# A change to a kernel

A Trainium2 kernel in Tile. Each change is traced through the code before it is run; then its result is given, and at the end why.

## The inputs

The reference program's inputs, by name, type and shape:

~~~text
x: float32 [128, 64, 128]
ctx_1024: float32 [128, 64, 128]
mask_1xS2_if1: int32 [1, 64]
L0_xattn_ln1_g: float32 [128]
L0_xattn_ln1_b: float32 [128]
L0_xattn_w_qkv: float32 [384, 128]
L0_xattn_w_prj1: float32 [128, 128]
L0_xattn_b_prj1: float32 [128]
L0_xattn_ln2_g: float32 [128]
L0_xattn_ln2_b: float32 [128]
L0_xattn_w_q: float32 [128, 128]
L0_xattn_w_kv: float32 [256, 128]
L0_xattn_w_prj2: float32 [128, 128]
L0_xattn_b_prj2: float32 [128]
L0_xattn_ln3_g: float32 [128]
L0_xattn_ln3_b: float32 [128]
L0_xattn_w_fc1: float32 [512, 128]
L0_xattn_b_fc1: float32 [512]
L0_xattn_w_fc2: float32 [128, 512]
L0_xattn_b_fc2: float32 [128]
L1_xattn_norm_w: float32 [128]
L1_xattn_Wq: float32 [128, 128]
L1_xattn_Wkv: float32 [256, 128]
L1_xattn_Wo: float32 [128, 128]
L2_xattn_Wqkv: float32 [128, 384]
L2_xattn_Wo1: float32 [128, 128]
L2_xattn_bo1: float32 [128]
L2_xattn_g1: float32 [128]
L2_xattn_b1: float32 [128]
L2_xattn_Wq: float32 [128, 128]
L2_xattn_Wk: float32 [128, 128]
L2_xattn_Wv: float32 [128, 128]
L2_xattn_Wo2: float32 [128, 128]
L2_xattn_bo2: float32 [128]
L2_xattn_g2: float32 [128]
L2_xattn_b2: float32 [128]
L2_xattn_W1: float32 [128, 512]
L2_xattn_bf1: float32 [512]
L2_xattn_W2: float32 [512, 128]
L2_xattn_bf2: float32 [128]
L2_xattn_g3: float32 [128]
L2_xattn_b3: float32 [128]
L3_xattn_Wqkv: float32 [128, 384]
L3_xattn_bqkv: float32 [384]
L3_xattn_Wos: float32 [128, 128]
L3_xattn_bos: float32 [128]
L3_xattn_Wq: float32 [128, 128]
L3_xattn_bq: float32 [128]
L3_xattn_Wkv: float32 [128, 256]
L3_xattn_bkv: float32 [256]
L3_xattn_Woc: float32 [128, 128]
L3_xattn_boc: float32 [128]
L3_xattn_W1: float32 [128, 512]
L3_xattn_b1: float32 [512]
L3_xattn_W2: float32 [512, 128]
L3_xattn_b2: float32 [128]
~~~

## The kernel

This version passes the check below. Lines that stand in the diff are not repeated here, as marked.

~~~python
from contextlib import ExitStack
import numpy as np
import concourse.bass as bass
import concourse.tile as tile
from concourse import mybir
from concourse._compat import with_exitstack
from concourse.masks import make_identity
F32 = mybir.dt.float32
BF16 = mybir.dt.bfloat16
I32 = mybir.dt.int32
AF = mybir.ActivationFunctionType
ALU = mybir.AluOpType
AX = mybir.AxisListType
PSUM = bass.MemoryType.PSUM
P = 128
SEQ = 64
HEADS = 16
HD = 8
NT = 4
GT = NT * P
GB = GT // SEQ
NU = 2
SG = GB // NU
TU = SG * SEQ
NP = HEADS // 2
NC = 4
HID = 512
NC4 = HID // P
SCALE = HD ** -0.5
BIG = 2.0 ** 100
SLOTS = 6
R_HEAD = HD * SLOTS
# ... lines 33 to 58 stand in the diff
    nc = tc.nc
    ng = x.shape[0] // GT
# ... lines 61 to 67 stand in the diff
    ps_2 = ctx.enter_context(tc.tile_pool(name="ps_2", bufs=2, space=PSUM))
    ps_n = ctx.enter_context(tc.tile_pool(name="ps_n", bufs=2, space=PSUM))
    ps_m = ctx.enter_context(tc.tile_pool(name="ps_m", bufs=2, space=PSUM))
    x_dram = x.rearrange("(g t p) d -> g p t d", t=NT, p=P)
    out_dram = out.rearrange("(g t p) d -> g p t d", t=NT, p=P)
    xs = [cp.tile([P, NT, P], F32, tag=f"x{g}", name=f"x{g}") for g in range(ng)]
    col_sb = cp.tile([P, len(COLS)], F32, tag="cols", name="col_sb")
    row_sb = cp.tile([P, len(ROWS) * P], F32, tag="rows", name="row_sb")
    const_sb = cp.tile([P, K_WIDTH], F32, tag="consts", name="const_sb")
    mask_i = cp.tile([P, SEQ], I32, tag="mask_i", name="mask_i")
    ws = [cp.tile([P, W_WIDTH[0]], F32, tag=f"w{i}", name=f"w{i}") for i in range(2)]
    def load_weights(n):
        nc.sync.dma_start(ws[n % 2][:, 0:W_WIDTH[n]], (w0, w1, w2, w3)[n])
    nc.sync.dma_start(xs[0], x_dram[0])
    nc.sync.dma_start(col_sb, cols)
    nc.sync.dma_start(const_sb, consts)
    nc.scalar.dma_start(mask_i, mask.to_broadcast([P, SEQ]))
    nc.scalar.dma_start(row_sb, rows.to_broadcast([P, len(ROWS) * P]))
    for g in range(1, ng):
        nc.scalar.dma_start(xs[g], x_dram[g])
    def wt(n, name):
        start, width = W_COLS[n][name]
        return ws[n % 2][:, start:start + width]
    def col(name):
        i = COLS.index(name)
        return col_sb[:, i:i + 1]
    def row(name):
        i = ROWS.index(name)
        return row_sb[:, i * P:(i + 1) * P].unsqueeze(1).to_broadcast([P, NT, P])
    ident = cp.tile([P, P], F32, tag="ident", name="ident")
    make_identity(nc, ident)
    ident_b = cp.tile([P, P], BF16, tag="ident_b", name="ident_b")
    nc.vector.tensor_copy(ident_b, ident)
    nhalf = cp.tile([P, NT], F32, tag="nhalf", name="nhalf")
    nc.gpsimd.memset(nhalf, -0.5)
    qes, kes = [], []
    for i in range(N_QK):
        qe = cp.tile([P, NP, TU], BF16, tag=f"qe{i}", name=f"qe{i}")
        ke = cp.tile([P, NP, 2, TU], BF16, tag=f"ke{i}", name=f"ke{i}")
        nc.vector.memset(qe[R_PAD:P], 0.0)
        nc.vector.memset(ke, 0.0)
        nc.vector.tensor_scalar(qe[R_PAD:P], qe[R_PAD:P], const_sb[R_PAD:P, K_ROWS:K_ROWS + 1], None, ALU.add)
        for e in range(2):
            nc.vector.tensor_scalar(
                ke[R_PAD:P, :, e, :], ke[R_PAD:P, :, e, :], const_sb[R_PAD:P, K_ROWS + 1 + e:K_ROWS + 2 + e], None,
                ALU.add,
            )
        qes.append(qe)
# ... lines 116 to 125 stand in the diff
    nc.vector.tensor_copy(pad, mask_i)
    pad_neg = cp.tile([P, SEQ], BF16, tag="pad_neg", name="pad_neg")
    nc.vector.tensor_scalar(pad_neg, pad, 1.0, BIG, ALU.subtract, ALU.mult)
# ... lines 129 to 141 stand in the diff
    bq_s = {}
    for name in ("L3_bq1", "L3_bq2"):
        bq_s[name] = cp.tile([P, 1], F32, tag=f"s_{name}", name=f"s_{name}")
        nc.vector.tensor_scalar(bq_s[name], col(name), SCALE, None, ALU.mult)
    plan = {}
    def put(slot, f, first=False):
        plan.setdefault((slot, not first), []).append(f)
    def put_normalized(at, xg, eps, rms=False):
        t_ = {}
        def stats():
            st = t_["st"] = p2.tile([P, NT, 6], F32, tag="st", name="st")
            for t in range(NT):
                nc.vector.bn_stats(st[:, t, :], xg[:, t, :])
        def gathered():
            mv = t_["mv"] = p2.tile([P, NT, 2], F32, tag="mv", name="mv")
            for t in range(NT):
                nc.vector.bn_aggr(mv[:, t, :], t_["st"][:, t, :])
        def spread():
            mv = t_["mv"]
            rstd = t_["rstd"] = p2.tile([P, NT], F32, tag="rstd", name="rstd")
            if rms:
                nc.gpsimd.tensor_tensor(rstd, mv[:, :, 0], mv[:, :, 0], ALU.mult)
                nc.gpsimd.tensor_tensor(rstd, rstd, mv[:, :, 1], ALU.add)
                nc.gpsimd.tensor_scalar(rstd, rstd, eps, None, ALU.add)
            else:
                nc.gpsimd.tensor_scalar(rstd, mv[:, :, 1], eps, None, ALU.add)
            nc.gpsimd.tensor_tensor(rstd, rstd, nhalf, ALU.pow)
        def scaled(ts):
            if ts[0] == 0:
                t_["xn"] = p2.tile([P, NT, P], F32, tag="xn", name="xn")
            xn, mv, rstd = t_["xn"], t_["mv"], t_["rstd"]
            for t in ts:
                if rms:
                    nc.vector.tensor_scalar(xn[:, t, :], xg[:, t, :], rstd[:, t:t + 1], None, ALU.mult)
                else:
# ... lines 177 to 187 stand in the diff
        def turn():
            pt = t_["pt"] = ps_m.tile([P, NT, P], F32, tag="m", name="pt")
            for t in range(NT):
                nc.tensor.transpose(pt[:, t, :], src()[:, t, :], ident)
        put(at, turn)
        put(at + 1, lambda: evacuate(t_["pt"].rearrange("p t d -> p (t d)")))
    def put_affine(at, xg, xn, g, b):
        put(at, lambda: nc.gpsimd.tensor_tensor(xg, xn(), row(g), ALU.mult))
        put(at + 1, lambda: nc.gpsimd.tensor_tensor(xg, xg, row(b), ALU.add))
    def put_hidden(at, s, g, st, out_bias):
        xg = xs[g]
        norm = s["norm"]
        if norm == "post_ln":
            put_affine(at - 4, xg, put_normalized(at - 10, xg, s["post_eps"]), s["g"], s["b"])
        src = lambda: xg
        if norm is not None:
            src = put_normalized(at, xg, s["eps"], norm == "rms")
        scale = col(s["g"]) if norm in ("ln", "rms", "post") and "g" in s else 1.0
        bias = col(s["b"]) if norm in ("ln", "post") and "b" in s else 0.0
        def evacuate(pt):
            hT = st["hT"] = p3.tile([P, GT], F32, tag="hT", name="hT")
            nc.scalar.activation(hT, pt, AF.Identity, scale=scale, bias=bias)
        put_transposed(at + AT_TURN, src, evacuate)
        if norm == "post":
            put_affine(at + AT_TURN, xg, src, s["g"], s["b"])
        if out_bias:
            put(at + AT_TURN + 2, lambda: nc.gpsimd.tensor_tensor(xg, xg, row(out_bias), ALU.add))
    def in_turns(a):
        return a.rearrange("p (u k b) -> p u k b", u=NU, b=SG)
    def by_turns(m):
        return m.unsqueeze(1).unsqueeze(3).to_broadcast([P, NU, SEQ, SG])
    rope_cos, rope_sin = (by_turns(const_sb[:, k:k + SEQ]) for k in (K_COS, K_SIN))
    def turn_of(b):
        return slice(b, b + (SEQ - 1) * SG + 1, SG)
    def keys_of(ke, rows, j, b):
        return ke[0:rows, j].rearrange("p e t -> p (e t)")[:, b:b + (2 * SEQ - 1) * SG + 1:SG]
    def put_factors(at, st, tag, w, wr, src, scale=1.0, bias=None, pad_by=None):
        t_ = {}
        def project(name, w):
            pm = t_[name] = ps_m.tile([P, GT], F32, tag="m", name="pm")
            nc.tensor.matmul(pm, w, src().rearrange("p (u b k) -> p u k b", u=NU, b=SG), start=True, stop=True)
        def new(name, tag):
            t_[name] = p2.tile([P, GT], F32, tag=tag, name=tag)
            return t_[name]
# ... lines 232 to 264 stand in the diff
        qt = st["qt"]
        qd = st["qd"] = dp.tile([P, SLOTS, GT], BF16, tag="qd", name="qd")
        nc.sync.dma_start(
            qd[:, 0:4, :].rearrange("p (a s) t -> p a s t", a=2), qt[:, 1:3, :].unsqueeze(1).to_broadcast([P, 2, 2, GT])
        )
        nc.sync.dma_start(qd[:, 4:6, :], qt[:, 0:2, :])
    def store_keys(st):
        kt = st["kt"]
        kd = st["kd"] = dp.tile([P, SLOTS, GT], BF16, tag="kd", name="kd")
        nc.sync.dma_start(
            kd[:, 0:4, :], bass.AP(tensor=kt.tensor, offset=kt.offset, ap=[kt.ap[0], [GT, 2], [1, 2 * GT]])
        )
        nc.sync.dma_start(kd[:, 4:6, :], kt[:, 1:3, :])
    half_count = [0]
    def expand(st, u):
        i = half_count[0] % N_QK
        half_count[0] += 1
        qe, ke = st["qe", u], st["ke", u] = qes[i], kes[i]
        row, pair = GT, 2 * HD * SLOTS * GT
        nc.sync.dma_start(qe[0:R_PAD], dram_ap(st["qd"], u * TU, [[row, R_PAD], [pair, NP], [1, TU]]))
        for e in range(2):
            nc.sync.dma_start(
                ke[e * R_HEAD:(e + 1) * R_HEAD, :, e, :],
                dram_ap(st["kd"], u * TU + e * R_HEAD * row, [[row, R_HEAD], [pair, NP], [1, TU]]),
            )
    def set_pad_row(on):
        pr = kes[half_count[0] % N_QK][R_PAD:R_PAD + 1].rearrange("p j e (k b) -> p (j e) k b", b=SG)
        if on:
            nc.vector.tensor_copy(pr, pad_neg[R_PAD:R_PAD + 1].unsqueeze(1).unsqueeze(3).to_broadcast([1, HEADS, SEQ, SG]))
        else:
            nc.vector.memset(pr, 0.0)
    def put_scores(at, s, st, u):
        t_ = {}
        m = mask_of.get(s["mask"])
        def scores(i):
            qe, ke = st["qe", u], st["ke", u]
# ... lines 301 to 307 stand in the diff
                        sc[b * SEQ:(b + 1) * SEQ, c].rearrange("p e k -> p (e k)"),
                        qe[0:R_MAX, NC * hh + c, turn_of(2 * t + b)],
                        keys_of(ke, R_MAX, NC * hh + c, 2 * t + b),
                        start=not m,
                        stop=not m or c == NC - 1,
                    )
        def maxima(i):
            if i == 0:
                t_["mx"] = p2.tile([P, NU, NP, 2], F32, tag="mx", name="mx")
            t, hh = divmod(i, 2)
            nc.vector.tensor_reduce(
                t_["mx"][:, t, NC * hh:NC * (hh + 1)].rearrange("p c e -> p (c e)"),
                t_[i].rearrange("p c e k -> p (c e) k"), AX.X, ALU.max,
            )
        def split():
            mx = t_["mx"].rearrange("p t j e -> p t (j e)")
            mt = t_["mt"] = p2.tile([P, NU, HEADS, 3], BF16, tag="mt", name="mt")
            d = p2.tile([P, NU, HEADS], F32, tag="d", name="d")
            nc.gpsimd.tensor_copy(mt[:, :, :, 0], mx)
            nc.gpsimd.tensor_tensor(d, mx, mt[:, :, :, 0], ALU.subtract)
            nc.gpsimd.tensor_copy(mt[:, :, :, 1], d)
            nc.gpsimd.tensor_tensor(mt[:, :, :, 2], d, mt[:, :, :, 1], ALU.subtract)
        def turn():
            pt = t_["pt"] = ps_m.tile([3 * HEADS, NU, P], BF16, tag="m", name="pmx")
            for t in range(NU):
                nc.tensor.transpose(pt[:, t, :], t_["mt"][:, t].rearrange("p c k -> p (c k)"), ident_b)
        def evacuate():
            ms = t_["ms"] = p2.tile([3 * HEADS, TU], BF16, tag="ms", name="ms")
            nc.scalar.copy(
                ms.rearrange("p (k b) -> p k b", b=SG), t_["pt"].rearrange("p t (b k) -> p k (t b)", b=2)
            )
        def store():
            t_["md"] = dp.tile([3 * HEADS, TU], BF16, tag="md", name="md")
            nc.sync.dma_start(t_["md"], t_["ms"])
        def load():
            nc.sync.dma_start(
                st["qe", u][R_MAX:P], dram_ap(t_["md"], 0, [[TU, 6], [6 * TU, NP], [1, TU]])
            )
# ... lines 346 to 352 stand in the diff
        m = mask_of.get(s["mask"])
        def scores(i):
            qe, ke = st["qe", u], st["ke", u]
# ... lines 356 to 362 stand in the diff
                        sc[:, c, b], keys_of(ke, P, 2 * i + c, b), qe[:, 2 * i + c, turn_of(b)],
                        start=not m, stop=not m or c * SG + b == 2 * SG - 1,
                    )
        def weights(i):
            e = p8.tile([P, GT], F32, tag="e", name="e")
            nc.scalar.activation(e, t_["sc", i], AF.Exp)
# ... lines 369 to 417 stand in the diff
                        t_["pv"][e * SEQ:(e + 1) * SEQ, b], st["src"][:, b * SEQ:(b + 1) * SEQ],
                        wv[:, e * SEQ:(e + 1) * SEQ], start=True, stop=True,
                    )
        def place():
            vbd = st["vbd"] = vbds[vbd_count[0] % N_V]
# ... lines 423 to 430 stand in the diff
        put(at + 3, place)
# ... lines 432 to 451 stand in the diff
        put_hidden(at, s, g, st, s.get("bo"))
        if s["cross"]:
            def context():
                st["src"] = p3.tile([P, GT], F32, tag="ctx", name="ctx")
                nc.sync.dma_start(st["src"], ctxT[:, g * GT:(g + 1) * GT])
            put(at + 4, context)
        else:
            put(at + AT_TURN + 1, lambda: st.update(src=st["hT"]))
        turned = lambda name: wt(n, s[name]) if name in s else None
        put_factors(at + AT_Q, st, "qt", wt(n, s["wq"]), turned("wqr"), lambda: st["hT"], SCALE,
                    bq_s[s["bq"]] if "bq" in s else None)
        put_factors(at + AT_K, st, "kt", wt(n, s["wk"]), turned("wkr"), lambda: st["src"], 1.0,
                    col(s["bk"]) if "bk" in s else None, pad if s["mask"] == "cross" else None)
        put(at + AT_STORE_Q, lambda: store_queries(st))
        put(at + AT_STORE_K, lambda: store_keys(st))
        put_values(at + AT_VALUES, s, st)
        if padded[0] != (s["mask"] == "cross"):
            padded[0], to_set[0] = not padded[0], N_QK
        for u in range(NU):
            if to_set[0]:
                to_set[0] -= 1
                put(at + HALF * u + AT_EXPAND, lambda on=padded[0]: set_pad_row(on))
            put(at + HALF * u + AT_EXPAND, lambda u=u: expand(st, u))
            put_scores(at + HALF * u, s, st, u)
            put_averages(at + HALF * u, s, st, u)
        put_out(at, s, g, st)
    def put_mlp(at, s, g):
        n, st = s["layer"], {}
        put_hidden(at, s, g, st, s["bf2"])
        fc1, fc2 = wt(n, "fc1"), wt(n, "fc2")
        def first(c):
# ... lines 483 to 489 stand in the diff
                st["po"] = ps_1.tile([P, NT, P], F32, tag="s", name="po")
            for k in range(NC4):
                nc.tensor.matmul(
                    st["po"][:, t, :], st["h", k][:, t * P:(t + 1) * P], fc2[:, k * P:(k + 1) * P],
                    start=k == 0, stop=k == NC4 - 1,
                )
        def close():
            nc.vector.tensor_tensor(xs[g], st["po"], xs[g], ALU.add)
            if s.get("last"):
                nc.sync.dma_start(out_dram[g], xs[g])
        for c in range(NC4):
            put(at + AT_FC1 + 2 * c, lambda c=c: first(c))
            put(at + AT_FC1 + 2 * c + 1, lambda c=c: activate(c))
            put(at + AT_FC2 + 2 * c - 1, lambda c=c: second(c))
        put(at + AT_FC2 + 2 * NC4 - 1, close)
    first = dict(wq="wq1", wk="wk1", wv="wv1", wo="wo1", cross=False)
    second = dict(wq="wq2", wk="wk2", wv="wv2", wo="wo2", cross=True)
    stages = [
        dict(layer=0, **first, norm="ln", eps=1e-5, g="L0_ln1_g", b="L0_ln1_b", mask="causal", bo="L0_bo1"),
        dict(layer=0, **second, norm="ln", eps=1e-5, g="L0_ln2_g", b="L0_ln2_b", mask=None, bo="L0_bo2"),
        dict(layer=0, act=AF.Gelu, norm="ln", eps=1e-5, g="L0_ln3_g", b="L0_ln3_b", bf2="L0_bf2", last=False),
        dict(layer=1, wq="wq", wqr="wqr", wk="wk", wkr="wkr", wv="wv", wo="wo", cross=True, rope=True,
             norm="rms", eps=1e-6, g="L1_norm_w", mask=None),
        dict(layer=2, **first, norm=None, mask="self", bo="L2_bo1"),
# ... lines 514 to 522 stand in the diff
    stages[-1]["last"] = True
    slot = 10
# ... lines 525 to 530 stand in the diff
    for key in sorted(plan):
        for f in plan[key]:
            f()
STAGES = slice(None)
def _tail(a):
# ... lines 536 to 543 stand in the diff
    f = np.float32
    half = HD // 2
    inv = (f(1.0) / f(10000.0) ** (np.arange(half, dtype=f) / f(half))).astype(f)
    ang = (np.arange(SEQ, dtype=f)[None, :] * inv[:, None]).astype(f)
    of = np.arange(P) % HD
    cos = np.cos(ang).astype(f)[of % half]
    sin = np.sin(ang).astype(f)[of % half] * np.where(of < half, f(-1), f(1))[:, None]
# ... lines 551 to 568 stand in the diff
             L[0]["w_fc1"].T, _tail(L[0]["w_fc2"].T))
    q, k, v = L[1]["Wq"], L[1]["Wkv"][:P], L[1]["Wkv"][P:]
    w1 = cat(q.T, _turned(q).T, k.T, _turned(k).T, wv(v.T), wo(L[1]["Wo"].T))
    q, k, v = np.split(L[2]["Wqkv"], 3, axis=1)
    w2 = cat(q, k, wv(v), wo(L[2]["Wo1"]), L[2]["Wq"], L[2]["Wk"], wv(L[2]["Wv"]), wo(L[2]["Wo2"]),
             L[2]["W1"], _tail(L[2]["W2"]))
    q, k, v = np.split(L[3]["Wqkv"], 3, axis=1)
    k2, v2 = np.split(L[3]["Wkv"], 2, axis=1)
    w3 = cat(q, k, wv(v), wo(L[3]["Wos"]), L[3]["Wq"], k2, wv(v2), wo(L[3]["Woc"]), L[3]["W1"], _tail(L[3]["W2"]))
    v = {f"L0_{k}": L[0][k] for k in ("ln1_g", "ln1_b", "ln2_g", "ln2_b", "ln3_g", "ln3_b")}
    v["L0_bo1"], v["L0_bo2"], v["L0_bf2"] = L[0]["b_prj1"], L[0]["b_prj2"], L[0]["b_fc2"]
    v["L1_norm_w"] = L[1]["norm_w"]
    v |= {f"L2_{k}": L[2][k] for k in ("g1", "b1", "g2", "b2", "g3", "b3", "bo1", "bo2", "bf2")}
# ... lines 582 to 589 stand in the diff
    x = a["x"]
    return {
        "x": np.ascontiguousarray(x.reshape(-1, P)),
        "ctxT": np.ascontiguousarray(a["ctx_1024"].reshape(-1, P).T),
        "mask": np.ascontiguousarray(a["mask_1xS2_if1"]),
        "w0": w0, "w1": w1, "w2": w2, "w3": w3,
        "cols": np.ascontiguousarray(np.stack([v[k] for k in COLS], axis=1)),
        "rows": np.ascontiguousarray(np.concatenate([v[k] for k in ROWS])[None, :]),
        "consts": _constants(),
    }
def _program(arrays):
    import concourse.bacc as bacc
    nc = bacc.Bacc("TRN2", target_bir_lowering=False, num_devices=1)
    args = [
        nc.dram_tensor(f"in_{k}_dram", v.shape, mybir.dt.from_np(v.dtype), kind="ExternalInput").ap()
        for k, v in arrays.items()
    ]
    args.append(nc.dram_tensor("out_0_dram", arrays["x"].shape, F32, kind="ExternalOutput").ap())
    with tile.TileContext(nc) as tc, tc.manual_schedule():
        kernel_body(tc, *args)
    return nc
def kernel(**inputs):
    from concourse.bass_utils import run_bass_kernel_spmd as run
    arrays = _arrays(inputs)
    nc = _program(arrays)
    r = run(nc, [{f"in_{k}_dram": v for k, v in arrays.items()}], core_ids=[0])
    return r.results[0]["out_0_dram"].reshape(inputs["x"].shape)
~~~

## The check

Each version is built for the chip and then run in the instruction-level simulator with its race detector on. The run must end, and the outputs must be finite and agree with the reference within bounds. A version can fail by a data race, a semaphore race, a deadlock, NaN or inf, wrong values, a read of memory that it has not written, or a refusal by the build. The simulator fills memory that was never written with NaN and refuses most reads of bytes that still belong to an earlier tile. Tile gives a tile its slot at its first write; tiles of one tag take their slots in the order in which the code first writes them, while other ready work may be reordered; a deadlock over slots is found when the kernel is built. The race detector takes semaphore waits and drains, with what follows from them, as order. Queue order serves between TensorE's matmuls and transposes, except in the row-tile case below; on another engine it does not order a compute instruction's write after an earlier compute instruction's read, whatever the distance. It also counts as data races, when nothing orders them, two engines on one PSUM bank and 32-partition quadrant, reads included; two matmuls from different row tiles of one tiling mode into one bank and quadrant; and two Pool instructions in which different Q7 cores both read or both write the same 16 partitions, the cores being counted from each operand's start partition. A wait on an engine's compute instruction covers its earlier compute instructions. Most reads of SBUF or PSUM bytes last written under another tensor's name are refused, padding included.

## Change 1, to the kernel above

~~~diff
--- before.py
+++ after.py
@@ -33,26 +33,36 @@
 R_PAD = 2 * R_HEAD
 R_MAX = P - 6
 W_COLS = {
-    0: dict(wq1=(0, 128), wk1=(128, 128), wv1=(256, 128), wo1=(384, 128), wq2=(512, 128), wk2=(640, 128),
-            wv2=(768, 128), wo2=(896, 128), fc1=(1024, 512), fc2=(1536, 512)),
-    1: dict(wq=(0, 128), wqr=(128, 128), wk=(256, 128), wkr=(384, 128), wv=(512, 128), wo=(640, 128)),
+    0: dict(wq1=(0, 128), wk1=(128, 128), wv1=(256, 128), wo1=(384, 256), wq2=(640, 128), wk2=(768, 128),
+            wv2=(896, 128), wo2=(1024, 256), fc1=(1280, 512), fc2=(1792, 512)),
+    1: dict(wq=(0, 128), wqr=(128, 128), wk=(256, 128), wkr=(384, 128), wv=(512, 128), wo=(640, 256)),
 }
 W_COLS[2] = W_COLS[3] = W_COLS[0]
-W_WIDTH = {0: 2048, 1: 768, 2: 2048, 3: 2048}
+W_WIDTH = {0: 2304, 1: 896, 2: 2304, 3: 2304}
 COLS = ["L0_ln1_g", "L0_ln1_b", "L0_ln2_g", "L0_ln2_b", "L0_ln3_g", "L0_ln3_b", "L1_norm_w",
-        "L2_g1", "L2_b1", "L2_g2", "L2_b2", "L3_bq1", "L3_bk1", "L3_bv1", "L3_bq2", "L3_bk2", "L3_bv2",
+        "L2_g1", "L2_b1", "L2_g2", "L2_b2", "L3_bq1", "L3_bk1", "L3_bq2", "L3_bk2",
+        *[f"L3_bv{i}_{h}" for i in (1, 2) for h in range(NU)],
         *[f"L{n}_bf1_{c}" for n in (0, 2, 3) for c in range(NC4)]]
 ROWS = ["L0_bo1", "L0_bo2", "L0_bf2", "L2_bo1", "L2_g1", "L2_b1", "L2_bo2", "L2_g2", "L2_b2", "L2_bf2",
         "L2_g3", "L2_b3", "L3_bo1", "L3_bo2", "L3_bf2"]
-K_COS, K_SIN, K_CAUSAL, K_ROWS, K_ONES, K_WIDTH = 0, 64, 128, 192, 195, 259
+K_COS, K_SIN, K_CAUSAL, K_ROWS, K_SPREAD, K_WIDTH = 0, 64, 128, 192, 195, 451
 N_QK = 5
 N_V = 2
+VW = 16
 BLOCK = 16
 HALF = BLOCK // NU
-AT_STATS, AT_NORM, AT_TURN = 0, 4, 6
+AT_TURN = 6
 AT_Q, AT_K, AT_STORE_Q, AT_STORE_K, AT_EXPAND = 8, 10, 18, 20, 22
 AT_SCORES, AT_MAXIMA, AT_WEIGHTS, AT_AVERAGE = 30, 38, 51, 59
-AT_VALUES, AT_CLOSE = 54, 81
+AT_VALUES, AT_EVACUATE = 54, 7
+AT_OUT = (8, 11, 15, 16, 17, 20, 24, 25, 26, 27, 28, 29)
+AT_TERMS = (0, 3, 5, 5, 8)
+AT_PLAIN = (2, 4, 5, 6)
+AT_BIASED = (2, 4, 5, 7, 8)
+AT_PADDED = (1, 3, 5, 7, 8)
+AT_ROPE = (1, 1, 2, 3, 5, 6, 7, 8)
+AT_NORMED = (0, 1, 2, 4, 5)
+ON_POOL, HIGH_ON_DVE = (), True
 AT_FC1, AT_FC2 = 30, 39
 @with_exitstack
 def kernel_body(ctx, tc, x, ctxT, mask, w0, w1, w2, w3, cols, rows, consts, out):
@@ -61,7 +71,6 @@
     cp = ctx.enter_context(tc.tile_pool(name="const", bufs=1))
     p2 = ctx.enter_context(tc.tile_pool(name="p2", bufs=2))
     p3 = ctx.enter_context(tc.tile_pool(name="p3", bufs=3))
-    p4 = ctx.enter_context(tc.tile_pool(name="p4", bufs=4))
     p8 = ctx.enter_context(tc.tile_pool(name="p8", bufs=8))
     dp = ctx.enter_context(tc.tile_pool(name="dram", bufs=4, space=bass.MemoryType.DRAM))
     ps_1 = ctx.enter_context(tc.tile_pool(name="ps_1", bufs=2, space=PSUM))
@@ -116,10 +125,15 @@
         kes.append(ke)
     vbds = []
     for i in range(N_V):
-        v = cp.tile([P, GB * NC, 4, 16], F32, tag=f"vbd{i}", name=f"vbd{i}")
+        v = cp.tile([P, GB * NP, 2, VW], F32, tag=f"vbd{i}", name=f"vbd{i}")
         nc.gpsimd.memset(v, 0.0)
+        for e in range(2):
+            nc.gpsimd.memset(v[e * SEQ:(e + 1) * SEQ, :, e, HD:HD + 1], 1.0)
         vbds.append(v)
-    ones = [const_sb[:, K_ONES + 32 * h:K_ONES + 32 * (h + 1)] for h in range(2)]
+    spread_b = cp.tile([3 * HEADS, NU, P], BF16, tag="spread_b", name="spread_b")
+    nc.vector.tensor_copy(
+        spread_b, const_sb[0:3 * HEADS, K_SPREAD:K_SPREAD + NU * P].rearrange("p (h f) -> p h f", h=NU)
+    )
     causal = const_sb[:, K_CAUSAL:K_CAUSAL + SEQ]
     by_seq = lambda m: m.unsqueeze(1).to_broadcast([P, GB, SEQ])
     pad = cp.tile([P, SEQ], F32, tag="pad", name="pad")
@@ -129,13 +143,13 @@
     def masks(name, sees):
         m = cp.tile([P, 2, SEQ], F32, tag="mask_t", name="mask_t")
         nc.vector.tensor_scalar(m, sees.unsqueeze(1).to_broadcast([P, 2, SEQ]), 1.0, BIG, ALU.subtract, ALU.mult)
-        by_q = cp.tile([P, GB, SEQ], BF16, tag=f"{name}_q", name=f"{name}_q")
-        nc.vector.tensor_copy(by_q, by_seq(m[:, 0, :]))
+        by_q = cp.tile([P, SEQ], BF16, tag=f"{name}_q", name=f"{name}_q")
+        nc.vector.tensor_copy(by_q, m[:, 0, :])
         pm = ps_m.tile([P, P], F32, tag="m", name="pm")
         nc.tensor.transpose(pm, m.rearrange("p e k -> p (e k)"), ident)
-        by_k = cp.tile([P, GB, SEQ], BF16, tag=f"{name}_k", name=f"{name}_k")
-        nc.vector.tensor_copy(by_k, by_seq(pm[:, 0:SEQ]))
-        return [t.rearrange("p b k -> p (b k)") for t in (by_q, by_k)]
+        by_k = cp.tile([P, SEQ], BF16, tag=f"{name}_k", name=f"{name}_k")
+        nc.vector.tensor_copy(by_k, pm[:, 0:SEQ])
+        return [by_seq(t) for t in (by_q, by_k)]
     self_sees = cp.tile([P, SEQ], F32, tag="self_sees", name="self_sees")
     nc.vector.tensor_mul(self_sees, causal, pad)
     mask_of = {"causal": masks("causal", causal), "self": masks("self", self_sees)}
@@ -177,11 +191,8 @@
                     nc.vector.tensor_scalar(
                         xn[:, t, :], xg[:, t, :], mv[:, t, 0:1], rstd[:, t:t + 1], ALU.subtract, ALU.mult
                     )
-        put(at, stats)
-        put(at + 1, gathered)
-        put(at + 2, spread)
-        put(at + 4, lambda: scaled((0, 1)))
-        put(at + 5, lambda: scaled((2, 3)))
+        for k, f in zip(AT_NORMED, (stats, gathered, spread, lambda: scaled((0, 1)), lambda: scaled((2, 3)))):
+            put(at + k, f)
         return lambda: t_["xn"]
     def put_transposed(at, src, evacuate):
         t_ = {}
@@ -232,33 +243,38 @@
         def terms():
             st[tag] = p2.tile([P, 3, GT], BF16, tag=tag, name=tag)
             return st[tag]
+        def scaled(dtype_tile):
+            return lambda: nc.scalar.activation(dtype_tile(), t_["a"], AF.Identity, scale=scale, bias=0.0 if bias is None else bias)
         put(at, lambda: project("a", w))
-        if wr is None and bias is None and pad_by is None:
-            put(at + 2, lambda: nc.scalar.mul(terms()[:, 1], t_["a"], scale))
-            put(at + 4, lambda: nc.vector.scalar_tensor_tensor(
-                new("r", "r"), t_["a"], scale, st[tag][:, 1], ALU.mult, ALU.subtract))
-            middle = at + 5
+        t = lambda: new("t", "t")
+        high = lambda: terms()[:, 1]
+        rest = lambda: new("r", "r")
+        if wr is not None:
+            steps = AT_ROPE
+            put(at + steps[0], lambda: project("b", wr))
+            put(at + steps[1], lambda: nc.vector.tensor_tensor(in_turns(t()), in_turns(t_["a"]), rope_cos, ALU.mult))
+            put(at + steps[2], lambda: nc.vector.tensor_tensor(in_turns(rest()), in_turns(t_["b"]), rope_sin, ALU.mult))
+            put(at + steps[3], lambda: nc.gpsimd.tensor_tensor(t_["t"], t_["t"], t_["r"], ALU.add))
+            put(at + steps[4], lambda: nc.scalar.mul(high(), t_["t"], scale))
+            put(at + steps[5], lambda: nc.vector.scalar_tensor_tensor(
+                rest(), t_["t"], scale, st[tag][:, 1], ALU.mult, ALU.subtract))
+        elif pad_by is not None:
+            steps = AT_PADDED
+            put(at + steps[0], lambda: nc.vector.tensor_tensor(in_turns(t()), in_turns(t_["a"]), by_turns(pad_by), ALU.mult))
+            put(at + steps[1], lambda: nc.scalar.copy(high(), t_["t"]))
+            put(at + steps[2], lambda: nc.gpsimd.tensor_tensor(rest(), t_["t"], st[tag][:, 1], ALU.subtract))
+        elif bias is not None or tag in ON_POOL:
+            steps = AT_BIASED
+            put(at + steps[0], scaled(t))
+            put(at + steps[1], lambda: (nc.vector.tensor_copy if HIGH_ON_DVE else nc.scalar.copy)(high(), t_["t"]))
+            put(at + steps[2], lambda: nc.gpsimd.tensor_tensor(rest(), t_["t"], st[tag][:, 1], ALU.subtract))
         else:
-            if wr is not None:
-                put(at + 1, lambda: project("b", wr))
-                put(at + 1, lambda: nc.vector.tensor_tensor(in_turns(new("t", "t")), in_turns(t_["a"]), rope_cos, ALU.mult))
-                put(at + 2, lambda: nc.vector.tensor_tensor(in_turns(new("u", "r")), in_turns(t_["b"]), rope_sin, ALU.mult))
-                put(at + 3, lambda: nc.gpsimd.tensor_tensor(t_["t"], t_["t"], t_["u"], ALU.add))
-                put(at + 5, lambda: nc.scalar.mul(terms()[:, 1], t_["t"], scale))
-            elif pad_by is not None:
-                put(at + 1, lambda: nc.vector.tensor_tensor(in_turns(new("t", "t")), in_turns(t_["a"]), by_turns(pad_by), ALU.mult))
-                put(at + 3, lambda: nc.scalar.copy(terms()[:, 1], t_["t"]))
-            else:
-                put(at + 2, lambda: nc.scalar.activation(new("t", "t"), t_["a"], AF.Identity, scale=scale, bias=bias))
-                put(at + 4, lambda: nc.vector.tensor_copy(terms()[:, 1], t_["t"]))
-            if wr is not None:
-                put(at + 6, lambda: nc.vector.scalar_tensor_tensor(
-                    new("r", "r"), t_["t"], scale, st[tag][:, 1], ALU.mult, ALU.subtract))
-            else:
-                put(at + 5, lambda: nc.gpsimd.tensor_tensor(new("r", "r"), t_["t"], st[tag][:, 1], ALU.subtract))
-            middle = at + 7
-        put(middle, lambda: nc.scalar.copy(st[tag][:, 2], t_["r"]))
-        put(middle + 1, lambda: nc.gpsimd.tensor_tensor(st[tag][:, 0], t_["r"], st[tag][:, 2], ALU.subtract))
+            steps = AT_PLAIN
+            put(at + steps[0], lambda: nc.scalar.mul(high(), t_["a"], scale))
+            put(at + steps[1], lambda: nc.vector.scalar_tensor_tensor(
+                rest(), t_["a"], scale, st[tag][:, 1], ALU.mult, ALU.subtract))
+        put(at + steps[-2], lambda: nc.scalar.copy(st[tag][:, 2], t_["r"]))
+        put(at + steps[-1], lambda: nc.gpsimd.tensor_tensor(st[tag][:, 0], t_["r"], st[tag][:, 2], ALU.subtract))
     def dram_ap(t, offset, ap):
         return bass.AP(tensor=t.tensor, offset=t.offset + offset, ap=ap)
     def store_queries(st):
@@ -301,7 +317,7 @@
             t, hh = divmod(i, 2)
             sc = t_[i] = ps_1.tile([P, NC, 2, SEQ], F32, tag="s", name="sc")
             if m:
-                nc.tensor.matmul(sc.rearrange("p c e k -> p (c e k)"), ident_b, m[0], start=True, stop=False)
+                nc.tensor.matmul(sc.rearrange("p c e k -> p (c e) k"), ident_b, m[0], start=True, stop=False)
             for c in range(NC):
                 for b in range(2):
                     nc.tensor.matmul(
@@ -346,7 +362,7 @@
         for i in range(4):
             put(at + AT_SCORES + 2 * i, lambda i=i: scores(i), True)
             put(at + AT_SCORES + 2 * i + 1, lambda i=i: maxima(i), True)
-        for k, f in ((0, split), (2, turn), (3, evacuate), (4, store), (7, load)):
+        for k, f in zip(AT_TERMS, (split, turn, evacuate, store, load)):
             put(at + AT_MAXIMA + k, f)
     def put_averages(at, s, st, u):
         t_ = {}
@@ -356,7 +372,7 @@
             sc = ps_2.tile([P, 2, SG, SEQ], F32, tag="w", name="sw")
             flat = t_["sc", i] = sc.rearrange("p c b q -> p (c b q)")
             if m:
-                nc.tensor.matmul(flat, ident_b, m[1], start=True, stop=False)
+                nc.tensor.matmul(sc.rearrange("p c b q -> p (c b) q"), ident_b, m[1], start=True, stop=False)
             for c in range(2):
                 for b in range(SG):
                     nc.tensor.matmul(
@@ -369,49 +385,35 @@
             t_["e", i] = e.rearrange("p (c b q) -> p c b q", c=2, b=SG)
         def average(b):
             if b == 0:
-                t_["av"] = ps_n.tile([P, 2, SG, SEQ], F32, tag="n", name="av")
-            vbd = st["vbd"].rearrange("p (b c) a d -> p b c (a d)", c=NC)
-            for hh in range(2):
+                t_["av"] = ps_n.tile([P, NU, SG, SEQ], F32, tag="n", name="av")
+            vbd = st["vbd"].rearrange("p (b c h) e v -> p b c h (e v)", c=NC, h=NU)
+            for h in range(NU):
                 for c in range(NC):
                     nc.tensor.matmul(
-                        t_["av"][32 * c:32 * (c + 1), 0, b],
-                        vbd[:, SG * u + b, c, 32 * hh:32 * (hh + 1)],
-                        t_["e", 2 * hh + c // 2][:, c % 2, b],
-                        start=hh == 0,
-                        stop=hh == 1,
+                        t_["av"][2 * VW * c:2 * VW * (c + 1), h, b],
+                        vbd[:, SG * u + b, c, h],
+                        t_["e", 2 * h + c // 2][:, c % 2, b],
+                        start=True,
+                        stop=True,
                     )
-        def sums():
-            for hh in range(2):
-                for c in range(NC):
-                    nc.tensor.matmul(
-                        t_["av"][32 * c:32 * (c + 1), 1].rearrange("p b q -> p (b q)"),
-                        ones[hh],
-                        t_["e", 2 * hh + c // 2][:, c % 2].rearrange("p b q -> p (b q)"),
-                        start=hh == 0,
-                        stop=hh == 1,
-                    )
-        def invert():
-            t_["rec"] = p2.tile([P, TU], F32, tag="rec", name="rec")
-            nc.vector.reciprocal(t_["rec"], t_["av"][:, 1].rearrange("p b q -> p (b q)"))
-        def divide():
+        def evacuate():
             if u == 0:
-                st["oT"] = p2.tile([P, GT], F32, tag="oT", name="oT")
-            o = st["oT"][:, TU * u:TU * (u + 1)]
-            nc.vector.tensor_tensor(o, t_["av"][:, 0].rearrange("p b q -> p (b q)"), t_["rec"], ALU.mult)
+                st["o"] = p2.tile([P, NU, GT], F32, tag="o", name="o")
+            nc.scalar.copy(
+                st["o"][:, :, TU * u:TU * (u + 1)], t_["av"].rearrange("p h b q -> p h (b q)")
+            )
         for i in range(4):
             put(at + AT_WEIGHTS + 2 * i, lambda i=i: scores(i), True)
             put(at + AT_WEIGHTS + 2 * i + 1, lambda i=i: weights(i), True)
             put(at + AT_AVERAGE + 2 * i, lambda i=i: average(i), True)
-        put(at + AT_AVERAGE + 7, sums)
-        put(at + AT_AVERAGE + 8, invert)
-        put(at + AT_AVERAGE + 10, divide)
+        put(at + AT_AVERAGE + AT_EVACUATE, evacuate)
     vbd_count = [0]
     def put_values(at, s, st):
         t_ = {}
         wv = wt(s["layer"], s["wv"])
         def project(bs):
             if bs[0] == 0:
-                t_["pv"] = ps_m.tile([P, GB, NC, 2, HD], F32, tag="m", name="pv")
+                t_["pv"] = ps_m.tile([P, GB, NC, NU, HD], F32, tag="m", name="pv")
             for b in bs:
                 for e in range(2):
                     nc.tensor.matmul(
@@ -423,8 +425,8 @@
             vbd_count[0] += 1
             for e in range(2):
                 half = slice(e * SEQ, (e + 1) * SEQ)
-                (nc.vector.tensor_copy if e else nc.scalar.copy)(
-                    vbd[half, :, 0:4:3, e * HD:(e + 1) * HD], t_["pv"][half].rearrange("p b c h d -> p (b c) h d")
+                nc.scalar.copy(
+                    vbd[half, :, e, 0:HD], t_["pv"][half].rearrange("p b c h d -> p (b c h) d")
                 )
         put(at, lambda: project(range(0, 4)))
         put(at + 1, lambda: project(range(4, 8)))
@@ -432,20 +434,60 @@
     def put_out(at, s, g, st):
         t_ = {}
         wo = wt(s["layer"], s["wo"])
-        def bias():
-            nc.scalar.activation(st["oT"], st["oT"], AF.Identity, bias=col(s["bv"]))
+        def store_sums():
+            t_["sd"] = dp.tile([2 * NC, NU, GT], F32, tag="sd", name="sd")
+            nc.sync.dma_start(t_["sd"], st["o"][HD:P:VW])
+        def load_sums():
+            t_["s"] = p2.tile([P, SEQ], F32, tag="s", name="s")
+            nc.sync.dma_start(t_["s"], t_["sd"].rearrange("c h (b q) -> (c h b) q", q=SEQ))
+        def invert():
+            nc.vector.reciprocal(t_["s"], t_["s"])
+        def split():
+            rest, rt = t_["s"], p2.tile([P, 3, SEQ], BF16, tag="rt", name="rt")
+            t_["rt"] = rt
+            nc.vector.tensor_copy(rt[:, 0], rest)
+            nc.vector.tensor_tensor(rest, rest, rt[:, 0], ALU.subtract)
+            nc.vector.tensor_copy(rt[:, 1], rest)
+            nc.vector.tensor_tensor(rt[:, 2], rest, rt[:, 1], ALU.subtract)
+        def store_terms():
+            t_["rd"] = dp.tile([3 * HEADS, GT], BF16, tag="rd", name="rd")
+            nc.sync.dma_start(t_["rd"].rearrange("(k c) (b q) -> (c b) k q", k=3, q=SEQ), t_["rt"])
+        def load_terms():
+            t_["r"] = p2.tile([3 * HEADS, GT], BF16, tag="rr", name="rr")
+            nc.sync.dma_start(t_["r"], t_["rd"])
+        def spread(h):
+            t_["p", h] = ps_1.tile([P, GT], F32, tag="s", name="pr")
+            nc.tensor.matmul(t_["p", h], spread_b[:, h], t_["r"], start=True, stop=True)
+        def divide(h):
+            nc.vector.tensor_tensor(st["o"][:, h], st["o"][:, h], t_["p", h], ALU.mult)
         def project():
             po = t_["po"] = ps_m.tile([P, NT, P], F32, tag="m", name="po")
             for t in range(NT):
-                nc.tensor.matmul(po[:, t, :], st["oT"][:, t * P:(t + 1) * P], wo, start=True, stop=True)
+                for h in range(NU):
+                    nc.tensor.matmul(
+                        po[:, t, :], st["o"][:, h, t * P:(t + 1) * P], wo[:, h * P:(h + 1) * P],
+                        start=h == 0, stop=h == NU - 1,
+                    )
         def close():
             nc.vector.tensor_tensor(xs[g], t_["po"], xs[g], ALU.add)
             if s.get("last"):
                 nc.sync.dma_start(out_dram[g], xs[g])
-        if "bv" in s:
-            put(at + AT_CLOSE - 2, bias)
-        put(at + AT_CLOSE, project)
-        put(at + AT_CLOSE + 1, close)
+        for k, f in zip(AT_OUT, (
+            store_sums, load_sums, invert, split, store_terms, load_terms,
+            lambda: spread(0), lambda: divide(0), lambda: spread(1), lambda: divide(1), project, close,
+        )):
+            put(at + AT_AVERAGE + HALF + k, f)
+    def fold_value_bias(i):
+        bv = p2.tile([P, NU, P], F32, tag="o", name="bv")
+        pb = ps_m.tile([P, P], F32, tag="m", name="pb")
+        for h in range(NU):
+            nc.vector.tensor_copy(bv[:, h], col(f"L3_bv{i}_{h}").to_broadcast([P, P]))
+        for h in range(NU):
+            nc.tensor.matmul(
+                pb, bv[:, h], wt(3, f"wo{i}")[:, h * P:(h + 1) * P], start=h == 0, stop=h == NU - 1
+            )
+        b = ROWS.index(f"L3_bo{i}") * P
+        nc.vector.tensor_tensor(row_sb[:, b:b + P], row_sb[:, b:b + P], pb, ALU.add)
     padded, to_set = [False], [0]
     def put_attention(at, s, g):
         n, st = s["layer"], {}
@@ -483,7 +525,7 @@
             pm = st["p", c] = ps_m.tile([P, GT], F32, tag="m", name="pm")
             nc.tensor.matmul(pm, fc1[:, c * P:(c + 1) * P], st["hT"], start=True, stop=True)
         def activate(c):
-            h = st["h", c] = p4.tile([P, GT], F32, tag="h", name="h")
+            h = st["h", c] = p8.tile([P, GT], F32, tag="e", name="h")
             nc.scalar.activation(h, st["p", c], s["act"], bias=col(f"L{n}_bf1_{c}"))
         def second(t):
             if t == 0:
@@ -514,9 +556,9 @@
         dict(layer=2, **second, norm="post", eps=1e-5, g="L2_g1", b="L2_b1", mask="cross", bo="L2_bo2"),
         dict(layer=2, act=AF.Gelu, norm="post", eps=1e-5, g="L2_g2", b="L2_b2", bf2="L2_bf2", last=False),
         dict(layer=3, **first, norm="post_ln", post_eps=1e-6, eps=1e-6, g="L2_g3", b="L2_b3", mask=None,
-             bq="L3_bq1", bk="L3_bk1", bv="L3_bv1", bo="L3_bo1"),
+             bq="L3_bq1", bk="L3_bk1", bo="L3_bo1"),
         dict(layer=3, **second, norm="ln", eps=1e-6, mask=None,
-             bq="L3_bq2", bk="L3_bk2", bv="L3_bv2", bo="L3_bo2"),
+             bq="L3_bq2", bk="L3_bk2", bo="L3_bo2"),
         dict(layer=3, act=AF.Gelu_apprx_tanh, norm="ln", eps=1e-6, bf2="L3_bf2", last=True),
     ]
     stages = stages[STAGES]
@@ -525,6 +567,9 @@
     for n, s in enumerate(stages):
         if n == 0 or stages[n - 1]["layer"] != s["layer"]:
             put(slot - (BLOCK if n else 10), lambda n=s["layer"]: load_weights(n), True)
+            if s["layer"] == 3:
+                for i in (1, 2):
+                    put(slot + i, lambda i=i: fold_value_bias(i))
         for g in range(ng):
             (put_mlp if "act" in s else put_attention)(slot, s, g)
             slot += BLOCK
@@ -536,8 +581,10 @@
     return a.reshape(NC4, P, -1).transpose(1, 0, 2).reshape(P, -1)
 def _turned(w):
     return w.reshape(HEADS, 2, HD // 2, -1)[:, ::-1].reshape(P, -1)
-def _by_pair():
-    return np.arange(P).reshape(2, NC, 2, HD).transpose(1, 0, 2, 3).reshape(-1)
+def _by_half(w):
+    out = np.zeros((NU, NC, 2, VW, w.shape[1]), w.dtype)
+    out[:, :, :, :HD] = w.reshape(NU, NC, 2, HD, -1)
+    return out.reshape(NU, P, -1).transpose(1, 0, 2).reshape(P, -1)
 def _by_head_of_pair():
     return np.arange(P).reshape(2, NC, 2, HD).transpose(2, 1, 0, 3).reshape(-1)
 def _constants():
@@ -551,18 +598,19 @@
     causal = np.tile(np.tril(np.ones((SEQ, SEQ), f)), (2, 1))
     rows = np.zeros((P, 3), f)
     rows[R_PAD, 0] = 1
-    ones = np.zeros((2, SEQ, 2, 2, 2, HD), f)
+    spread = np.zeros((P, NU, 2 * NC, VW), f)
+    for c in range(2 * NC):
+        for h in range(NU):
+            spread[NU * c + h:3 * HEADS:HEADS, h, c, :HD] = 1
     for e in range(2):
         rows[R_MAX + 3 * e:R_MAX + 3 * e + 3, 1 + e] = -1
-        for h in range(2):
-            ones[e, :, h, h, e] = 1
-    return np.ascontiguousarray(np.concatenate([cos, sin, causal, rows, ones.reshape(P, -1)], axis=1).astype(f))
+    return np.ascontiguousarray(np.concatenate([cos, sin, causal, rows, spread.reshape(P, -1)], axis=1).astype(f))
 def _arrays(inputs):
     a = {k: np.asarray(v) for k, v in inputs.items()}
     L = [{k[len(f"L{n}_xattn_"):]: v for k, v in a.items() if k.startswith(f"L{n}_xattn_")} for n in range(4)]
     cat = lambda *parts: np.ascontiguousarray(np.concatenate(parts, axis=1))
     wv = lambda w: w[:, _by_head_of_pair()]
-    wo = lambda w: w[_by_pair()]
+    wo = _by_half
     q, k, v = np.split(L[0]["w_qkv"].T, 3, axis=1)
     k2, v2 = np.split(L[0]["w_kv"].T, 2, axis=1)
     w0 = cat(q, k, wv(v), wo(L[0]["w_prj1"].T), L[0]["w_q"].T, k2, wv(v2), wo(L[0]["w_prj2"].T),
@@ -582,8 +630,8 @@
     v["L3_bq1"], v["L3_bk1"], v["L3_bv1"] = np.split(L[3]["bqkv"], 3)
     v["L3_bq2"] = L[3]["bq"]
     v["L3_bk2"], v["L3_bv2"] = np.split(L[3]["bkv"], 2)
-    for name in ("L3_bv1", "L3_bv2"):
-        v[name] = v[name][_by_pair()]
+    for i in (1, 2):
+        v[f"L3_bv{i}_0"], v[f"L3_bv{i}_1"] = _by_half(v[f"L3_bv{i}"][:, None]).T
     v["L3_bo1"], v["L3_bo2"], v["L3_bf2"] = L[3]["bos"], L[3]["boc"], L[3]["b2"]
     for n, b in ((0, L[0]["b_fc1"]), (2, L[2]["bf1"]), (3, L[3]["b1"])):
         v |= {f"L{n}_bf1_{c}": b[c * P:(c + 1) * P] for c in range(NC4)}
~~~

### Trace

1. Hunks, in diff order.
 - Constants: `wo` widens to 256 columns, COLS gains split value biases, `K_SPREAD` replaces `K_ONES`, the slot tables become tuples.
 - Pools: `p4` goes.
 - `vbds` becomes [P, 64, 2, 16] with ones in column HD; `spread_b` is new.
 - Masks shrink to [P, SEQ] and are broadcast.
 - `put_normalized` and `put_factors` are driven by tables.
 - `AT_TERMS` moves the `pmx` turn, evacuate, store and load.
 - Averages: `av` is [P, NU, SG, SEQ], with no `sums`; `o` replaces `oT` and `rec`.
 - `put_out`: sums go through DRAM (`sd`, `rd`), then `spread` in ps_1 tag "s", divide, and a two-part project.
 - `fold_value_bias` uses p2 tag "o" and ps_m tag "m".
 - MLP `h` moves to p8 tag "e".
 - Host code: `_by_half`, `spread`.

2. Weight columns. Layer 0: 3·128+256+3·128+256+512+512 = 2304. Layer 1: 5·128+256 = 896. Constants: 195+256 = 451. All match. `_by_half` on a [128,1] bias gives (128,2), and `.T` unpacks into two rows; the COLS names exist in `v`.

3. SBUF growth. `ws` +2048 bytes, `o` 8192 against `oT` 4096 and `rec` 2048, `rr` 2048, `rt` 768, `s` 512, `spread_b` 512, consts 768, two columns 8. Removed: `p4` 8192 and four masks at 896 saved each. The net is negative, so no sum is needed.

4. Values and averages. `place` writes `vbd[half, :, e, 0:HD]` from `pv` in (b c h) order. `_by_head_of_pair` orders wv columns (e, c, h, d), which agrees. For h=1, c=3 the weights are `t_["e", 3][:, 1]`, pair 2·3+1 = 7 = 4h+c. Output partitions are 32c+16e+v, and v=8 holds the sum through the ones memset. All 128 partitions and 2·4·64 = 512 columns of `av` are written before `evacuate`. Each matmul is its own group, so `start=True` clearing bank × quadrant bits spoils no open sum: the Trainium skill's PSUM page says bits are cleared, not data.

5. Normalisation. `st["o"][HD:P:VW]` gives partitions 8, 24, …, 120, eight rows, into `sd` [8,2,512]. `load_sums` flattens (c h b) to 8·2·8 = 128 rows. `rd` rows are 16k + (2c+h); host `spread` sets rows `NU*c+h:48:16`. The columns are 16c+v with v<8, matching `av`. Unused rows multiply finite values by 0, and `wo` has zero rows there. `rt` terms 0, 1 and 2 are written before `store_terms`. No unwritten byte is found.

6. Could the Pool memsets race? `nc.gpsimd.memset(v, 0.0)` writes partitions 64–79 with core 4; the new memset at e=1 starts at partition 64, so core 0 writes them. That is a different-core write pair and needs a wait. Both touch one Tile tile, so a WAW dependency is tracked, and Tile generates the semaphores, same-engine dependencies included; only TensorE pairs are described as relying on queue order. A residual risk stays here.

7. Masks. The moving operand `m[0]` is [P, 8, 64] with step 0, and the output view `p (c e) k` is [P, 8, 64]. The shapes agree. In scores the mask group still opens the bank with `start=True`, and the later matmuls add.

8. Ordering of xs. `close` sits at at+67+29 = at+96. The earlier `close` at 82, followed by a stats read at the next stage, needs 16·ng ≥ 82, hence ng ≥ 6. At ng = 6 both fall in slot 96, and the older block's entry is appended first. The order holds.

9. `o`: first written at 66, last read by `project` at 95. Blocks at 66, 82 and 98 give at most two live, with bufs=2. `bv` comes at slot+1 of layer 3, after a whole MLP stage; the last `o` ended at slot−17 for ng=6. `row_sb` is first used for layer 3 at slot+8, after the fold, and `ws[1]` is loaded at slot−16.

10. ps_1 "s". `spread` falls at 91 and 93, `divide` at 92 and 94. Scores are allocated on even offsets and released by maxima on odd ones, so at most two are live. During the first MLP blocks, `po` (38–46) plus one `pr` makes two, and no `sc` is there. `po`, `pr` and `sc` would meet at at'+46 only if an attention block stood three before the last MLP block, which ng ≥ 6 excludes.

11. ps_m "m". `pmx` is now live over offsets 41–43 (mod 16: 9–11), Q over 8–12, and K starts at 10: three tiles for two slots. K's matmul waits for `pmx`'s ACT copy at slot 11. ACT work before it (Q's `mul`, `weights`, `evacuate` at 74) depends only on earlier PE work, so the wait clears. The earlier version already had three live (`pv`, `pmx` and Q at slot 8), so code order is not a single strict sequence.

12. p8 "e" with `h`. Take the first MLP block at a. The attention block a−32 writes u=1 weights at a+28, 30, 32, 34, released by its last `average` at a+41. `h` is written at a+31, 33, 35, 37. Block a−16 writes a weight at a+36. The u=0 tiles of a−32 leave at a+33. At a+37 the live tiles are 4 + 3 + 1 = 8, so `h[3]` needs a ninth slot. Does that lock? `second(0)` at a+38 reads `h[3]` and stands before `average` at a+39 and a+41 on TensorE. Held strictly to code order per engine, this is a cycle.

13. The averages do not depend on `h[3]`: their four weights are already written, `av` was first written at a+35, and their vbd was placed. They are ready, while `second(0)` is not. The check allows other ready work to be reordered; first writes of one tag keep code order, and the averages make no first write there. They can run, release four "e" slots, and let `h[3]` proceed. How `manual_schedule` treats this is not printed, so this is the riskiest access.

14. `put_factors`. The offsets in the tuples equal the former numbers (2,4,5,6; 2,4,5,7,8; 1,3,5,7,8; rope 1,1,2,3,5,6,7,8). In rope, `t_["r"]` holds the sine product until the add, then is rebound by `rest()` before the copy that reads it.

15. Weighing. Values, shapes, writers and banks agree. Two risks remain: the "e" slot pressure at the first MLP block, closed by ready averages being free to go ahead, and the Pool memset pair, closed by Tile's dependency wait. Neither is certain to fail. The forecast is a pass, with a slot deadlock the likeliest failure.

Verdict before the run: it passes the check (chance of passing: 62 in 100).

### Result

The version deadlocked.

~~~text
DeadlockException: Deadlock detected!
Tile h_12164 (needed by I-12165, InstActivation from kernel.py::529) is waiting for a slot of tag 'e' of pool 'p8' (bufs=8); all of that tag's slots are held by e_11988, e_12020, e_12062, e_12099, e_12138, h_12060, h_12092, h_12136.
If the tiles on a line above must be live at the same time, raise bufs= for their tag or give some of them another tag.
  line 662, in kernel: nc = _program(arrays)
  line 656, in _program: with tile.TileContext(nc) as tc, tc.manual_schedule():
~~~

## Trying a fix

Step 12 found this: `h_12164` is `h[3]`. The holders `e_11988`, `e_12020`, `e_12062`, `e_12099` are block a−32's, `e_12138` is block a−16's, and three are `h`. Moving `h` into `p8` tag "e" set it off. The repair tried here supplies the ninth slot.

~~~diff
--- before.py
+++ after.py
@@ -72,5 +72,5 @@
     p2 = ctx.enter_context(tc.tile_pool(name="p2", bufs=2))
     p3 = ctx.enter_context(tc.tile_pool(name="p3", bufs=3))
-    p8 = ctx.enter_context(tc.tile_pool(name="p8", bufs=8))
+    p8 = ctx.enter_context(tc.tile_pool(name="p8", bufs=9))
     dp = ctx.enter_context(tc.tile_pool(name="dram", bufs=4, space=bass.MemoryType.DRAM))
     ps_1 = ctx.enter_context(tc.tile_pool(name="ps_1", bufs=2, space=PSUM))
~~~

With `h[3]` placed, `second(0)` can run and TensorE reaches `average` at a+41, which frees four slots. The weights at a+38 and a+40 may wait, but no TensorE work before a+41 needs them. Later demand stays within nine. Against the original, SBUF changes by 8712 − 3584 − 8192 + 2048 = −1016 bytes per partition, so space holds. A hidden PSUM slot cycle or a race remains the main risk. Chance of passing: 77 in 100.

The patched version passed the check.

The run confirms that a ninth slot lets the build and the check finish; it was not run on a chip. The patch cures the fault and keeps `h` on tag "e", for 2048 bytes per partition more. "Later demand stays within nine" holds only from a+41 on: before that, in written order, `4 + 3` weights and `4` `h` tiles make 11 at a+40, so the weights of a+38 and a+40 wait for `average` at a+41. A separate tag for `h` would be another place, if space were found for its four slots.

## Why change 1 failed

The rule is the one that the build applies to slots: a tile without a free slot waits for a release, and under `tc.manual_schedule()` that release must not come, in its engine's written order, behind work that needs the tile. Before the change `h` had the four slots of `p4` to itself, so `second(0)` never waited on a reader of the attention weights that is written after it. Nine slots are enough because the tiles still waiting after `h[3]` are weights that no work ahead of the last `average` needs.

On a chip. The build stops while the instructions are being ordered, so no program exists and nothing reaches a chip.

The trace in hindsight. Step 12 had both the count and the cycle through `second(0)`. Step 13 then argued it away: "They can run, release four "e" slots, and let `h[3]` proceed." It assumed, without checking, that the `average` matmuls would be moved ahead of the blocked `second(0)`, although `kernel_body` is traced under `tc.manual_schedule()`. That other ready work may be reordered is a permission and guarantees no rescue.

The written order was there to read in the printed slot tables before the run. Step 15 repeated the same closing. Its other risk, the Pool `memset` pair of step 6, still stands in the patched version, so it was not this failure. The space terms of step 3 recount to a net of -3064 bytes, as its sign said, which left room for one more slot of 2048.

To carry over. Under `tc.manual_schedule()`, when tiles of one stage are moved onto another stage's tag, count the live tiles at each first write in written order, and if the releasing reads are written after work on the same engine that needs the waiting tile, treat it as a deadlock instead of relying on the scheduler to move them ahead.
